# A change to a kernel

A Trainium2 kernel in raw Bass. Each change is traced through the code before it is run; then its result is given, and at the end why.

## The inputs

From the reference program:

~~~python
kernel_name = 'mk_recurrent_d1_jaxref_r4_c70a21'
~~~

The reference program's inputs, by name, type and shape:

~~~text
L0_attn_x: float32 [4, 1024, 256]
L0_attn_W_q: float32 [256, 256]
L0_attn_W_k: float32 [256, 256]
L0_attn_W_v: float32 [256, 256]
L0_attn_W_o: float32 [256, 256]
L0_ffn_wqkv: float32 [2, 256, 1536]
L0_ffn_q_scale: float32 [2, 64]
L0_ffn_k_scale: float32 [2, 64]
L0_ffn_wo: float32 [2, 512, 256]
L0_ffn_ln_g: float32 [2, 256]
L0_ffn_ln_b: float32 [2, 256]
L0_ffn_w1: float32 [2, 256, 1364]
L0_ffn_b1: float32 [2, 1364]
L0_ffn_w2: float32 [2, 682, 256]
L0_ffn_b2: float32 [2, 256]
~~~

## The kernel

This version passes the check below. Parts that the changes do not touch are left out, as marked.

~~~python
import numpy as np
import concourse.bass as bass
from concourse import mybir
from contextlib import ExitStack
F32 = mybir.dt.float32
F32R = mybir.dt.float32r
BF16 = mybir.dt.bfloat16
ALU = mybir.AluOpType
ACT = mybir.ActivationFunctionType
AX = mybir.AxisListType
P = 128
D = 256
KD = D // P
BATCH, SEQ = 4, 1024
TOK = BATCH * SEQ
TILES = TOK // P
TPB = SEQ // P
SUP = 4
SUPERS = TILES // SUP
ST_ROWS = BATCH * (SEQ + 1)
CH, CD = 16, 16
GH = 4
CG = CH // GH
CS = CD ** -0.5
VW = 32
PAIRS = [(0, 0), (0, 1), (0, 2), (1, 0), (1, 1), (2, 0)]
SHIFT_ROW = len(PAIRS) * CD
SROWS = SHIFT_ROW + 2
SLOTS = 3
LOADS = 2 * len(PAIRS) + 1
LAYERS = 2
LH, LD = 8, 64
INNER = LH * LD
KI = INNER // P
HID = 682
HC = 6
QK_SCALE = 8.0
NEG = -1e30
WHOLE = HID // P
# ... lines 40 to 42 left out
ONE = 1
# ... lines 44 to 52 left out
    qs, ks, vin, _, _ = K.stacks
# ... lines 54 to 61 left out
        sb = lambda n, s, d: c.enter_context(nc.sbuf_tensor(n, s, d))
        ps = lambda n, s, d: c.enter_context(nc.psum_tensor(n, s, d))
        mine = []
        def sem(name):
            mine.append(c.enter_context(nc.semaphore(name)))
            return mine[-1]
        wst = sb("p1_wst", [P, KD, 768], F32)
        whi = sb("p1_whi", [P, KD, 768], F32R)
        wlo = sb("p1_wlo", [P, KD, 768], F32R)
# ... lines 71 to 76 left out
        thi = sb("p1_thi", [P, 2, KD, SUP * P], F32R)
        tlo = sb("p1_tlo", [P, 2, KD, SUP * P], F32R)
# ... lines 79 to 81 left out
        pT = ps("p1_pT", [P, KD, 512], F32)
        pQ = ps("p1_pQ", [P, 4, 512], F32)
        pV = ps("p1_pV", [P, 2, 2, D], F32)
        w_loaded, w_hi, w_split, masked = sem("p1_w_loaded"), sem("p1_w_hi"), sem("p1_w_split"), sem("p1_masked")
        x_loaded = [sem(f"p1_x_loaded{i}") for i in range(2)]
# ... lines 87 to 90 left out
        t_ready, t_hi, t_lo = sem("p1_t_ready"), sem("p1_t_hi"), sem("p1_t_lo")
# ... lines 92 to 98 left out
        block = c.enter_context(nc.Block())
        def steps(e, first, step):
            first()
            with e.Fori(0, SUPERS // 2 - 1) as it:
                for j in range(2):
                    step(it * 2 + j, j, it, False)
            step(SUPERS - 2, 0, SUPERS // 2 - 1, False)
            step(SUPERS - 1, 1, SUPERS // 2 - 1, True)
# ... lines 107 to 132 left out
            def step(s, j, it, final):
                store_xn(s, j, it)
                if not final and not (isinstance(s, int) and s >= SUPERS - 2):
                    sp.dma_start(xin[:, j], x_t[s + 2]).then_inc(x_loaded[j], 16)
                rest_of(s, j, it)
# ... lines 138 to 153 left out
            def step(s, j, it, final):
                if not final:
                    rstd_of(s + 1, 1 - j)
                for g in range(CG):
                    pool.wait_ge(part1, ONE + s * CG + g + 1)
                    pool.tensor_tensor(parts[:, g, 2], rest[:, g], parts[:, g, 1],
                                       ALU.subtract).then_inc(part2, 1)
# ... lines 161 to 177 left out
        def _(act):
            act.wait_ge(w_loaded, ONE + 32)
            act.activation(whi[:, :, :], wst[:, :, :], ACT.Copy).then_inc(w_hi, 1)
            def hi_of(s, j):
                act.wait_ge(t_ready, ONE + s + 1)
                act.activation(thi[:, j], pT[:, :, :], ACT.Copy).then_inc(t_hi, 1)
            def step(s, j, it, final):
                for g in range(CG):
                    u = s * CG + g
                    act.wait_ge(q_ready, ONE + u + 1)
                    act.wait_ge(part_stored[g], ONE + s * 16)
                    act.activation(parts[:, g, 0], pQ[:, g], ACT.Copy).then_inc(part0, 1)
                    act.wait_ge(rest_ready, ONE + CG + u + 1)
                    act.activation(parts[:, g, 1], rest[:, g], ACT.Copy).then_inc(part1, 1)
                    if g == CG - 2 and not final:
                        hi_of(s + 1, 1 - j)
            steps(act, lambda: hi_of(0, 0), step)
# ... lines 195 to 214 left out
            def lo_of(s, j):
                dve.wait_ge(t_hi, ONE + s + 1)
                dve.tensor_tensor(tlo[:, j], pT[:, :, :], thi[:, j].bitcast(F32), ALU.subtract).then_inc(t_lo, 1)
# ... lines 218 to 318 left out
        sb = lambda n, s, d: c.enter_context(nc.sbuf_tensor(n, s, d))
        ps = lambda n, s, d: c.enter_context(nc.psum_tensor(n, s, d))
        mine = []
        def sem(name):
            mine.append(c.enter_context(nc.semaphore(name)))
            return mine[-1]
# ... lines 325 to 337 left out
        pO = ps("ca_pO", [P, 512], F32)
# ... lines 339 to 347 left out
        block = c.enter_context(nc.Block())
# ... lines 349 to 374 left out
            def step(n, u, it, started, more):
                for i, k in enumerate(DIAGONAL):
                    if i == SPREAD_AT and more:
                        spread(u + 1, it)
                    for pair in range(2):
                        p = pr[:, k % 2, pair, :, 0:P]
                        pool.wait_ge(p_ready, ONE + 2 + n * 2 * NSTEP + 2 * k + pair + 1)
                        pool.sem_inc(K.passed, 1)
                        pool.affine_select(out=p, in_=p, compare_op=ALU.is_ge, fill=0.0, base=0,
                                           pattern=[[0, 2], [1, P]], channel_multiplier=-1).then_inc(cut, 1)
# ... lines 385 to 403 left out
            def step(n, u, it, started, more):
                at, _ = plan(started, more)
                if n and n - 1 + SLOTS < ITERS:
                    sp.wait_ge(s_ready, ONE + n * 2 * NSTEP)
                    load(n - 1 + SLOTS, (u - 1) % SLOTS)
                for job, kind, half in sum(at, []):
                    if kind == "out":
                        store(n - half, half, n * RJ + job + 1)
                    elif kind == "shift":
                        place_shift((u + 1) % SLOTS, n * RJ + job + 1)
# ... lines 414 to 511 left out
            def step(n, u, it, started, more):
                for k in range(NSTEP):
                    q0, w = span(k)
                    for pair in range(2):
                        act.wait_ge(s_ready, ONE + n * 2 * NSTEP + 2 * k + pair + 1)
                        act.wait_ge(pv_done, ONE + n * NSTEP + max(k - 1, 0))
                        act.activation(pr[:, k % 2, pair, :, 0:w], pS[:, pair, :, 0:w], ACT.Exp,
                                       scale=CS).then_inc(p_ready, 1)
                    if k == 0 and started:
                        copy_out(n - 1, 1)
                    if k == TPB // 2:
                        copy_out(n, 0)
# ... lines 524 to 591 left out
def load_h(sp, F, layer, X, s, j):
    r0 = (2 * layer + 1) * ST_ROWS + s * SUP * P + s * SUP // TPB + 1
    for cols, first in ((slice(0, P), r0), (slice(P, D), r0 - 1)):
        sp.dma_start(F.hh[:, j, :, cols], X[bass.ds(first, SUP * P), cols].rearrange("(n p) d -> p n d", p=P))\
          .then_inc(F.sems["h_loaded"][j], 16)
def score_place(h):
    return 2 * (h // 4) + h % 2, h // 2 % 2
def phase_window(nc, K, W, F, layer, X, wqkv, wo, qk_scales, w1):
    NW = TILES
# ... lines 601 to 603 left out
    base, masks = K.base, K.masks
    S = W.sems
    g0 = layer * NW
    def steps(e, step):
        with e.Fori(0, NW // 4 - 1) as it:
            for j in range(4):
                step(it * 4 + j, j, it)
        for j in range(4):
            step(NW - 4 + j, j, NW // 4 - 1)
# ... lines 613 to 621 left out
    with nc.Block() as block:
# ... lines 623 to 653 left out
            def step(w, j, it):
                if isinstance(w, int) and w == NW - 4:
                    start_feed()
                sp.wait_ge(S["x1_ready"], ONE + 2 + g0 + w + 1)
                sp.dma_start(X[bass.ds(stage_row(2 * layer + 1, w), P), :], x1[:, j % 2])\
                  .then_inc(S["x1_stored"][j % 2], 16)
                nxt = ahead(w, j, it, 4)
                if nxt:
                    load(*nxt)
# ... lines 663 to 667 left out
        def _(pool):
# ... lines 669 to 679 left out
            def add(w, j, it):
# ... lines 681 to 701 left out
            def step(w, j, it):
                nxt = ahead(w, j, it, 2)
                if nxt:
                    pool.wait_ge(S["pn_ready"], ONE + 2 * (g0 + w) + 2)
                rope(nxt)
            steps(pool, step)
        @block.scalar
        def _(act):
            act.dma_start(scales[:, :, :], qk_scales[layer][None].broadcast_to([P, 4, LD])).then_inc(S["w_loaded"], 16)
            act.dma_start(wo_st[:, :, :], wo[layer].rearrange("(k p) n -> p k n", p=P)).then_inc(S["w_loaded"], 16)
            def turned(w, j, it):
# ... lines 713 to 721 left out
            def exps(w, j, it, hf):
                act.wait_ge(S["max_ready"], ONE + 2 * (g0 + w) + hf + 1)
                for h in range(4 * hf, 4 * hf + 4):
                    bank, slot = score_place(h)
# ... lines 726 to 790 left out
        def _(dve):
            def split(i, lo, st, hi):
                dve.wait_ge(S["w_hi"], ONE + 4 * layer + i + 1)
                dve.tensor_tensor(lo, st, hi.bitcast(F32), ALU.subtract).then_inc(S["w_split"], 1)
            def lo_of(w, j, it):
                dve.wait_ge(S["t_hi"], ONE + g0 + w + 1)
                dve.tensor_tensor(tlo[:, j % 2], pX[:, 3, 0:D].rearrange("p (k t) -> p k t", k=KD),
                                  thi[:, j % 2].bitcast(F32), ALU.subtract).then_inc(S["t_lo"], 1)
# ... lines 799 to 884 left out
        def _(pe):
# ... lines 886 to 891 left out
            def project(w, j, it):
                pe.wait_ge(S["t_lo"], ONE + g0 + w + 1)
                for z in range(3):
# ... lines 895 to 908 left out
                    terms = [(t, m, k) for k in range(KD) for t, m in ((thi, qkv_hi), (thi, qkv_lo), (tlo, qkv_hi))]
# ... lines 910 to 933 left out
            def attend(w, j, it):
                last = min(w + 3, NW) if isinstance(w, int) else w + 3
# ... lines 936 to 955 left out
            def turn_k(w, j, it):
                last = min(w + 2, NW) if isinstance(w, int) else w + 2
# ... lines 958 to 963 left out
            def turn_q(w, j, it):
                last = min(w + 2, NW) if isinstance(w, int) else w + 2
# ... lines 966 to 969 left out
            def output(w, j, it):
                pe.wait_ge(S["ot_hi"], ONE + g0 + w + 1)
                terms = [(oth, m, k) for k in range(KI) for m in (wo_hi, wo_lo)] + [(otl, wo_hi, k) for k in range(KI)]
# ... lines 973 to 978 left out
            def score(w, j, it, hf):
# ... lines 980 to 984 left out
                for c in (2 * hf, 2 * hf + 1):
                    for r in range(2):
                        rows = slice(r * LD, (r + 1) * LD)
                        bank, slot = score_place(2 * c + r)
# ... lines 989 to 1001 left out
            pe.wait_ge(S["w_split"], ONE + 4 * layer + 4)
            pe.sem_inc(K.passed, 1)
            def step(w, j, it):
                a1, a2, a3 = (ahead(w, j, it, n) for n in (1, 2, 3))
                if a2:
                    project(*a2)
                attend(w, j, it)
                if a3:
                    turn_h(*a3)
                if a1:
                    score(*a1, 0)
# ... lines 1013 to 1019 stand in the diff
    (w2_st, w2_hi, w2_lo, b1a, b1g, lng, lnb, b2t, hh, xr, stt, mv, ve, rstd, hn, hf, thi, tlo, gl, af,
     ahi, alo, xb, x2, pT, pH, pO) = F.tensors
# ... lines 1022 to 1037 stand in the diff
        half = slice(3 * P * part, (3, WHOLE)[part] * P)
        return w[:, :, 0:TAIL_COL].rearrange("p k (z c) -> p k z c", z=2)[:, :, :, half]
    with nc.Block() as block:
        @block.sync
        def _(sp):
            def load(dst, src, columns=False, sem="w_loaded"):
                sp.dma_start(dst, src, allow_slow_non_contiguous=columns).then_inc(S[sem], 16)
            def row(stage, s):
                return stage * ST_ROWS + s * N + s * SUP // TPB + 1
            load(lng[:, :], ln_g[layer].rearrange("(k p) -> p k", p=P), True, sem="ln_loaded")
            load(lnb[:, :], ln_b[layer].rearrange("(k p) -> p k", p=P), True, sem="ln_loaded")
# ... lines 1049 to 1059 left out
            def load_x(s, j):
                sp.dma_start(xr[:, j], X[bass.ds(row(2 * layer + 1, s), N), :].rearrange("(n p) d -> p n d", p=P))\
                  .then_inc(S["x_loaded"][j], 16)
            def store(s, j):
                sp.wait_ge(S["x2_ready"], ONE + 2 + SUP * (g0 + s + 1))
                sp.dma_start(X[bass.ds(row(2 * layer + 2, s), N), :].rearrange("(n p) d -> p n d", p=P), x2[:, j])\
                  .then_inc(S["x2_stored"][j], 16)
            load_x(0, 0)
# ... lines 1068 to 1073 stand in the diff
                    load_h(sp, F, layer, X, s + 2, j)
                store(s - 1, 1 - j)
                if within(s, 1) is not None:
                    sp.wait_ge(S["xb_ready"], ONE + g0 + s)
                    load_x(s + 1, 1 - j)
            steps(sp, step)
            for j in range(2):
                sp.wait_ge(S["x2_stored"][j], ONE + (layer + 1) * (NS // 2) * 16)
            sp.sem_inc(K.passed, 1)
        @block.gpsimd
        def _(pool):
# ... lines 1085 to 1096 left out
            def low(s, j, ch):
                u = (g0 + s) * HC + ch
                pool.wait_ge(S["a_hi"], ONE + u + 1)
                pool.tensor_tensor(alo[:, j, ch], af[:, ch % 2], ahi[:, j, ch].bitcast(F32), ALU.subtract)\
                    .then_inc(S["a_lo"], 1)
            rstd_of(0, 0)
            rstd_of(1, 1)
            def body(s, j, it):
                for ch in range(WHOLE):
                    low(s, j, ch)
                    if ch == 1 and within(s, 2) is not None:
                        rstd_of(s + 2, j)
            body(0, 0, 0)
# ... lines 1110 to 1119 stand in the diff
            for part in range(3):
                act.activation(chunks_of(w1_hi, part), chunks_of(w1_st, part), ACT.Copy).then_inc(S["w_hi"], 1)
            def turned(s, j):
                act.wait_ge(S["t_ready"], ONE + g0 + s + 1)
                act.wait_ge(S["t_lo"], ONE + g0 + s)
                for k in range(KD):
                    ins = act.activation(hf[:, k], pT[:, k], ACT.Identity, bias=lnb[:, k:k + 1], scale=lng[:, k:k + 1])
                    ins.then_inc(S["hf_ready"], 1)
                act.wait_ge(S["hf_ready"], ONE + KD * (g0 + s + 1))
                act.activation(thi[:, j], hf[:, :, :], ACT.Copy).then_inc(S["t_hi"], 1)
            def gelus(s, j, midway=lambda: None):
                for ch in range(HC):
                    if ch == HC // 2:
                        midway()
                    u = (g0 + s) * HC + ch
                    act.wait_ge(S["g_ready"], ONE + u + 1)
                    act.wait_ge(S["act_ready"], ONE + u + 1)
                    rows = slice(0, P) if ch < WHOLE else slice(GATE_ROW, GATE_ROW + TAIL)
                    act.activation(gl[rows, ch % 2], pH[rows, ch % 2, 1], ACT.Gelu, bias=b1g[rows, ch:ch + 1])\
# ... lines 1139 to 1144 stand in the diff
            act.activation(w2_hi[:, :, :], w2_st[:, :, :], ACT.Copy).then_inc(S["w_hi"], 1)
            gelus(0, 0, lambda: turned(1, 1))
            def step(s, j, it):
                if within(s, 1) is not None:
# ... lines 1149 to 1155 stand in the diff
                dve.wait_ge(S["h_loaded"][j], ONE + (layer * (NS // 2) + it + 1) * 32)
                for n in range(SUP):
                    dve.bn_stats(stt[:, j, n], hh[:, j, n]).then_inc(S["stats"], 1)
                dve.wait_ge(S["stats"], ONE + (g0 + s) * SUP + SUP)
                dve.sem_inc(K.passed, 1)
# ... lines 1161 to 1168 left out
            def lo_of(s, j):
                dve.wait_ge(S["t_hi"], ONE + g0 + s + 1)
                dve.tensor_tensor(tlo[:, j], hf[:, :, :], thi[:, j].bitcast(F32), ALU.subtract).then_inc(S["t_lo"], 1)
            def gated(s, j, ch):
# ... lines 1173 to 1175 left out
                if ch < WHOLE:
                    dve.scalar_tensor_tensor(af[:, ch % 2], pH[:, ch % 2, 0], b1a[:, ch:ch + 1], gl[:, ch % 2],
                                             ALU.add, ALU.mult).then_inc(S["act_ready"], 1)
                else:
                    rows = slice(GATE_ROW, GATE_ROW + TAIL)
                    for row0 in (0, GATE_ROW):
                        ins = dve.scalar_tensor_tensor(af[row0:row0 + TAIL, ch % 2], pH[0:TAIL, ch % 2, 1],
                                                       b1a[rows, ch:ch + 1], gl[rows, ch % 2], ALU.add, ALU.mult)
                    ins.then_inc(S["act_ready"], 1)
            def tail_low(s, j):
                u = (g0 + s) * HC + WHOLE
                rows = slice(GATE_ROW, GATE_ROW + TAIL)
# ... lines 1188 to 1201 stand in the diff
                    if within(s, 2) is not None:
                        if ch == 2:
# ... lines 1204 to 1209 stand in the diff
                dve.wait_ge(S["w_hi"], ONE + 4 * layer + part + 1)
                dve.tensor_tensor(chunks_of(w1_lo, part), chunks_of(w1_st, part), chunks_of(w1_hi, part).bitcast(F32),
                                  ALU.subtract).then_inc(S["w_split"], 1)
# ... lines 1213 to 1218 left out
            dve.wait_ge(S["w_hi"], ONE + 4 * layer + 4)
            dve.tensor_tensor(w2_lo[:, :, :], w2_st[:, :, :], w2_hi[:, :, :].bitcast(F32), ALU.subtract)\
               .then_inc(S["w_split"], 1)
# ... lines 1222 to 1228 left out
            tail_low(0, 0)
            def step(s, j, it):
                if within(s, 1) is not None:
# ... lines 1232 to 1237 stand in the diff
        def _(pe):
# ... lines 1239 to 1244 stand in the diff
                ins.then_inc(S["t_ready"], 1)
            def up(s, j, midway=lambda: None):
                pe.wait_ge(S["t_lo"], ONE + g0 + s + 1)
                for ch in range(HC):
# ... lines 1249 to 1251 left out
                    pe.wait_ge(S["act_ready"], ONE + u + 1)
                    for half in range(2) if ch < WHOLE else (1,):
                        col = half * HA + ch * P if ch < WHOLE else TAIL_COL
                        cols = slice(col, col + P)
                        terms = [(m, t, k) for k in range(KD) for m, t in ((w1_hi, thi), (w1_hi, tlo), (w1_lo, thi))]
                        for i, (m, t, k) in enumerate(terms):
# ... lines 1258 to 1265 stand in the diff
                    ts = slice(n * P, (n + 1) * P)
                    terms = [(t, m, ch) for ch in range(WHOLE) for t, m in ((ahi, w2_hi), (ahi, w2_lo), (alo, w2_hi))]
                    terms += [(ahi, w2_hi, WHOLE), (ahi, w2_lo, WHOLE)]
                    for i, (t, m, ch) in enumerate(terms):
# ... lines 1270 to 1275 stand in the diff
                pe.wait_ge(S["w_split"], ONE + 4 * layer + 3)
                turn(1, 1)
            up(0, 0, midway)
            pe.wait_ge(S["w_split"], ONE + 4 * layer + 4)
            pe.sem_inc(K.passed, 1)
            def step(s, j, it):
# ... lines 1282 to 1420 stand in the diff
    sems.update({n: [c.enter_context(nc.semaphore(f"{prefix}{n}{i}")) for i in range(k)] for n, k in rings.items()})
    return sems
def start_at_one(e, sems):
    for s in sems:
        for x in (s if isinstance(s, list) else [s]):
            e.sem_inc(x, ONE)
# ... lines 1427 to 1434 stand in the diff
        sb("xt", [P, 4, D], F32), sb("hs", [P, 4, P], F32),
        sb("thi", [P, 2, KD, P], F32R), sb("tlo", [P, 2, KD, P], F32R),
        sb("qk", [P, 2, 2 * INNER], F32), sb("sq", [P, 2 * INNER], F32),
# ... lines 1438 to 1440 left out
        sb("v", [P, 4, INNER], F32), sb("kt", [P, KI, 2, P], F32), sb("qt", [P, KI, P], F32),
        sb("sm", [P, LH, 2 * P], F32), sb("nmax", [P, LH], F32), sb("sums", [P, LH], F32), sb("rsum", [P, LH], F32),
        sb("pe", [P, LH, 2 * P], F32), sb("pn", [P, LH, 2 * P], F32), sb("pt", [P, 4, 512], F32),
# ... lines 1444 to 1451 stand in the diff
        sb("b1a", [P, HC], F32), sb("b1g", [P, HC], F32), sb("lng", [P, KD], F32), sb("lnb", [P, KD], F32),
        sb("b2t", [P, D], F32), F.hh, sb("xr", [P, 2, SUP, D], F32),
        sb("stt", [P, 2, SUP, 6], F32), sb("mv", [P, 2, SUP, 2], F32), sb("ve", [P, 2, SUP], F32),
        sb("rstd", [P, 2, SUP], F32), sb("hn", [P, 2, SUP, D], F32), sb("hf", [P, KD, N], F32),
        sb("thi", [P, 2, KD, N], F32R), sb("tlo", [P, 2, KD, N], F32R), sb("gl", [P, 2, N], F32),
# ... lines 1457 to 1462 stand in the diff
        X = nc.dram_tensor("X", [(2 * LAYERS + 1) * ST_ROWS, D], F32, kind="Internal").ap()
        QKP = nc.dram_tensor("QKP", [BATCH * CG, P, 3, SEQ], BF16, kind="Internal").ap()
        VA = nc.dram_tensor("VA", [BATCH, CG, P, TPB, GH * CD], F32, kind="Internal").ap()
        AO = nc.dram_tensor("AO", [TOK, D], F32, kind="Internal").ap()
        K = Named()
        K.passed = c.enter_context(nc.semaphore("passed"))
        K.ident = sb("ident", [P, P], F32)
        K.identb = sb("identb", [P, P], BF16)
        K.mhalf = sb("mhalf", [P, 2 * LH], F32)
        K.zeros = sb("zeros", [(2 * LAYERS + 1) * BATCH, D], F32)
        K.masks = sb("masks", [P, 3, 2 * P], F32)
        K.base = sb("base", [P, TPB, 4, LD], F32)
        WS = semaphores(c, nc, "w_", (
# ... lines 1476 to 1478 left out
            "pt_first", "pt_last", "kt_ready", "kt_copied", "qt_ready", "qt_copied", "ot_ready", "ot_hi", "ot_lo",
            "tc_ready", "qkn_ready", "s_ready", "wo_ready"), {"qkv_loaded": 3, "x_loaded": 4, "x1_stored": 2})
        FS = semaphores(c, nc, "f_", (
# ... lines 1482 to 1488 stand in the diff
        K.zeroed = zeroed = c.enter_context(nc.semaphore("zeroed"))
        with nc.Block() as block:
            @block.gpsimd
            def _(pool):
                pool.memset(K.mhalf[:, :], -0.5)
                pool.memset(K.zeros[:, :], 0.0).then_inc(made, 1)
                pool.wait_ge(made, 1)
                pool.memset(K.ident[:, :], 0.0).then_inc(made, 1)
                pool.memset(K.identb[:, :], 0.0).then_inc(made, 1)
                pool.wait_ge(made, 3)
                for t in (K.ident, K.identb):
                    pool.affine_select(out=t[:, :], in_=t[:, :], compare_op=ALU.not_equal, fill=1.0,
                                       base=0, pattern=[[-1, P]], channel_multiplier=1).then_inc(made, 1)
            @block.sync
            def _(sp):
                sp.dma_start(K.base[:, :, :, :], tables).then_inc(zeroed, 16)
                sp.wait_ge(made, 1)
                sp.dma_start(X.rearrange("(g r) d -> g r d", r=SEQ + 1)[:, 0, :], K.zeros[:, :]).then_inc(zeroed, 16)
        with ExitStack() as c1:
            K.stacks = (c1.enter_context(nc.sbuf_tensor("ca_qs", [SROWS, SLOTS, GH, SEQ], BF16)),
                        c1.enter_context(nc.sbuf_tensor("ca_ks", [SROWS, SLOTS, GH, SEQ], BF16)),
                        c1.enter_context(nc.sbuf_tensor("ca_vin", [P, SLOTS, TPB, GH * CD], F32)),
                        c1.enter_context(nc.sbuf_tensor("ca_va", [P, SLOTS, TPB, GH * VW], F32)),
                        [c1.enter_context(nc.semaphore(f"ca_loaded{i}")) for i in range(SLOTS)])
            phase_project(nc, K, x, X, QKP, VA, wqk, wv)
            phase_causal(nc, K, QKP, VA, AO)
        with ExitStack() as c2:
            sb2 = lambda n, s, d: c2.enter_context(nc.sbuf_tensor(n, s, d))
# ... lines 1517 to 1532 stand in the diff
    inv = (f(1) / f(10000) ** (half / f(LD))).astype(f)
    t = np.arange(SEQ, dtype=f)
    freqs = t[:, None] * inv[None, :]
    base = ((half + f(0.4 * LD)) / f(1.4 * LD)).astype(f)
# ... lines 1537 to 1565 left out
~~~

## The check

Each version is built for the chip and then run in the instruction-level simulator with its race detector on. The run must end, and the outputs must be finite and agree with the reference within bounds. A version can fail by a data race, a semaphore race, a deadlock, NaN or inf, wrong values, a read of memory that it has not written, or a refusal by the build. The simulator fills memory that was never written with NaN and refuses most reads of bytes that still belong to an earlier tile.

## Change 1, to the kernel above

~~~diff
--- before.py
+++ after.py
@@ -1013,7 +1013,7 @@
                     score(*a1, 1)
                 output(w, j, it)
             steps(pe, step)
-def phase_feed(nc, K, W, F, layer, X, ln_g, ln_b, b1, w2, b2):
+def phase_feed(nc, K, W, F, layer, X, ln_g, ln_b, b1, w2, b2, AO, x, woc, out):
     NS = SUPERS
     N = SUP * P
     HA = WHOLE * P
@@ -1022,16 +1022,26 @@
     w1_st, w1_hi, w1_lo = W.weights
     S = F.sems
     g0 = layer * NS
+    closing = layer == LAYERS - 1
+    O = F.closing
+    L = NS - 1
+    a = [w1_st[:, j, 0:SUP * D].rearrange("p (n d) -> p n d", n=SUP) for j in range(2)]
+    by_tile = lambda t, n: t[:, n // 2, n % 2 * D:(n % 2 + 1) * D]
+    gate = [w1_st[:, :, SUP * D:SUP * D + N], gl]
+    spare = K.base[:, :, :, :].rearrange("p t f d -> p (t f d)").rearrange("p (z n d) -> p z n d", z=2, n=SUP)
+    xi = [spare[:, 0], hh[:, 1]]
+    prod = [spare[:, 1], af]
+    wo_st = w2_st[:, 0:KD]
+    res = [w2_st[:, KD:KD + SUP], xr[:, 0]]
+    last = lambda s: int(s == L)
+    a_hi = lambda s: [thi[:, 0, k] if s == L else alo[:, k, HC - 1] for k in range(KD)]
+    a_lo = lambda s: [tlo[:, 0, k] if s == L else O.lo[:, k] for k in range(KD)]
+    tiles = lambda d: d.rearrange("(s n p) d -> s p n d", n=SUP, p=P)
     def steps(e, step):
-        with e.Fori(0, NS // 2 - 2) as it:
-            step(it * 2 + 1, 1, it)
-            step(it * 2 + 2, 0, it + 1)
-        step(NS - 3, 1, NS // 2 - 2)
-        step(NS - 2, 0, NS // 2 - 1)
-        step(NS - 1, 1, NS // 2 - 1)
-        step(NS, 0, NS // 2)
+        for s in range(1, NS + 1):
+            step(s, s % 2, s // 2)
     def within(s, n):
-        return None if isinstance(s, int) and s + n >= NS else s + n
+        return None if s + n >= NS else s + n
     def chunks_of(w, part):
         if part == 2:
             return w[:, :, TAIL_COL:TAIL_COL + P]
@@ -1068,6 +1078,42 @@
             load_x(1, 1)
             sp.wait_ge(S["hn_ready"], ONE + g0 + 1)
             load_h(sp, F, layer, X, 2, 0)
+            def load_a(s):
+                sp.dma_start(a[s % 2], tiles(AO)[s]).then_inc(O.a_loaded[s % 2], 16)
+            def load_xi(s):
+                sp.dma_start(xi[last(s)], tiles(x)[s]).then_inc(O.xi_loaded, 16)
+            def finished(s):
+                sp.wait_ge(O.res_ready, ONE + s + 1)
+                sp.dma_start(tiles(out)[s], res[0]).then_inc(O.stored, 16)
+                if s + 1 < L:
+                    load_xi(s + 1)
+            def closing_step(s, j, it):
+                if within(s, 2) is not None:
+                    sp.wait_ge(S["hn_ready"], ONE + g0 + s + 1)
+                    load_h(sp, F, layer, X, s + 2, j)
+                if within(s, 1) is not None:
+                    sp.wait_ge(S["xb_ready"], ONE + g0 + s)
+                    load_x(s + 1, 1 - j)
+                if s >= 3:
+                    finished(s - 3)
+                if s >= 2 and s < NS:
+                    sp.wait_ge(O.turned, ONE + s - 2 + 1)
+                    load_a(s)
+            if closing:
+                sp.wait_ge(S["w_split"], ONE + 4 * layer + 4)
+                sp.dma_start(wo_st, woc.rearrange("(k p) n -> p k n", p=P)).then_inc(O.wo_loaded, 16)
+                load_a(0)
+                load_a(1)
+                load_xi(0)
+                steps(sp, closing_step)
+                sp.wait_ge(S["hn_ready"], ONE + g0 + NS)
+                load_xi(L)
+                finished(L - 1)
+                for n in range(SUP):
+                    sp.wait_ge(O.res_ready, ONE + L + n + 1)
+                    sp.dma_start(tiles(out)[L][:, n], res[1][:, n]).then_inc(O.stored, 16)
+                sp.wait_ge(O.stored, ONE + (L + SUP) * 16)
+                return
             def step(s, j, it):
                 if within(s, 2) is not None:
                     sp.wait_ge(S["hn_ready"], ONE + g0 + s + 1)
@@ -1110,10 +1156,19 @@
             def step(s, j, it):
                 if within(s, 0) is not None:
                     body(s, j, it)
+            def gated_sum(s):
+                pool.wait_ge(O.xi_loaded, ONE + (s + 1) * 16)
+                pool.wait_ge(O.prod_ready, ONE + (s + 1) * SUP)
+                pool.wait_ge(O.stored, ONE + s * 16)
+                pool.tensor_tensor(res[0], prod[0], xi[0], ALU.add).then_inc(O.res_ready, 1)
             def whole(s, j, it):
                 add_b2(s - 1, 1 - j, it - 1 + j)
+                if closing and s >= 3:
+                    gated_sum(s - 3)
                 step(s, j, it)
             steps(pool, whole)
+            if closing:
+                gated_sum(L - 1)
         @block.scalar
         def _(act):
             act.wait_ge(S["w1_loaded"], ONE + (layer + 1) * 4 * 16)
@@ -1139,6 +1194,18 @@
                        .then_inc(S["gelu_done"], 1)
                     act.wait_ge(S["act_ready"], ONE + 2 + u + 1)
                     act.activation(ahi[:, j, ch], af[:, ch % 2], ACT.Copy).then_inc(S["a_hi"], 1)
+                    if closing and ch == HC // 2 and s >= 2:
+                        attended(s - 2)
+            def attended(s):
+                act.wait_ge(O.turned, ONE + s + 1)
+                for k in range(KD):
+                    ins = act.activation(a_hi(s)[k], pT[:, k], ACT.Copy)
+                ins.then_inc(O.hi, 1)
+            def silus(s):
+                act.wait_ge(S["x2_ready"], ONE + 2 + SUP * (g0 + s + 1))
+                act.wait_ge(O.prod_ready, ONE + s * SUP)
+                act.activation(gate[0], x2[:, s % 2].rearrange("p (k n) d -> p k (n d)", k=KD), ACT.Silu)\
+                   .then_inc(O.gate_ready, 1)
             act.wait_ge(S["ln_loaded"], ONE + (layer + 1) * 2 * 16)
             turned(0, 0)
             act.wait_ge(S["w_loaded"], ONE + (layer + 1) * 8 * 16)
@@ -1149,7 +1216,19 @@
                     turned(s + 1, 1 - j)
                 if within(s, 0) is not None:
                     gelus(s, j)
+                if closing and s == 1:
+                    act.wait_ge(O.wo_loaded, ONE + 16)
+                    act.activation(O.wo_hi[:, :, :], wo_st, ACT.Copy).then_inc(O.wo_split, 1)
+                if closing and s == NS:
+                    attended(s - 2)
+                    attended(L)
+                if closing and s >= 2:
+                    silus(s - 2)
             steps(act, step)
+            if closing:
+                for n in range(SUP):
+                    act.wait_ge(S["x2_ready"], ONE + 2 + SUP * (g0 + L) + n + 1)
+                    act.activation(by_tile(gate[1], n), x2[:, L % 2, n], ACT.Silu).then_inc(O.gate_ready, 1)
         @block.vector
         def _(dve):
             def moments(s, j, it):
@@ -1188,14 +1267,48 @@
                 dve.wait_ge(S["a_hi"], ONE + u + 1)
                 dve.tensor_tensor(ahi[rows, j, WHOLE], af[rows, WHOLE % 2], ahi[rows, j, WHOLE].bitcast(F32),
                                   ALU.subtract).then_inc(S["tail_lo"], 1)
+            def attended_lo(s):
+                dve.wait_ge(O.hi, ONE + s + 1)
+                for k in range(KD):
+                    ins = dve.tensor_tensor(a_lo(s)[k], pT[:, k], a_hi(s)[k].bitcast(F32), ALU.subtract)
+                ins.then_inc(O.lo_ready, 1)
+            def gated_output(s, n):
+                if n == 0:
+                    dve.wait_ge(O.gate_ready, ONE + s + 1)
+                    dve.wait_ge(O.res_ready, ONE + s)
+                dve.wait_ge(O.ao_ready, ONE + s * SUP + n + 1)
+                dve.tensor_tensor(prod[0][:, n], pO[:, n % 2, D:2 * D], by_tile(gate[0], n), ALU.mult)\
+                   .then_inc(O.prod_ready, 1)
+            def closing_tile(n):
+                dve.wait_ge(O.gate_ready, ONE + L + n + 1)
+                dve.wait_ge(O.ao_ready, ONE + L * SUP + n + 1)
+                dve.tensor_tensor(by_tile(prod[1], n), pH[:, n // 2, n % 2, 0:D], by_tile(gate[1], n), ALU.mult)\
+                   .then_inc(O.prod_ready, 1)
+                dve.wait_ge(O.prod_ready, ONE + L * SUP + n + 1)
+                if n == 0:
+                    dve.wait_ge(O.xi_loaded, ONE + NS * 16)
+                    dve.wait_ge(O.res_ready, ONE + L)
+                dve.tensor_tensor(res[1][:, n], by_tile(prod[1], n), xi[1][:, n], ALU.add).then_inc(O.res_ready, 1)
             def residual(s, j, it):
                 dve.wait_ge(S["xb_ready"], ONE + g0 + s + 1)
-                dve.wait_ge(S["x2_stored"][j], ONE + (layer * (NS // 2) + it) * 16)
+                if closing:
+                    dve.wait_ge(O.gate_ready, ONE + max(s - 1, 0))
+                else:
+                    dve.wait_ge(S["x2_stored"][j], ONE + (layer * (NS // 2) + it) * 16)
                 for n in range(SUP):
                     if n == SUP - 1 and within(s, 1) is not None:
                         tail_low(s + 1, 1 - j)
+                    if closing and s == L and n == SUP - 1:
+                        gated_output(s - 1, n)
+                        closing_tile(0)
+                        closing_tile(1)
                     dve.wait_ge(S["o_ready"], ONE + (g0 + s) * SUP + n + 1)
                     dve.tensor_tensor(x2[:, j, n], pO[:, n % 2, 0:D], xb[:, j, n], ALU.add).then_inc(S["x2_ready"], 1)
+                    if closing and s >= 1 and (s < L or n < SUP - 1):
+                        gated_output(s - 1, n)
+                if closing and s == L:
+                    closing_tile(2)
+                    closing_tile(3)
             def body(s, j, it):
                 for ch in range(HC):
                     gated(s, j, ch)
@@ -1204,6 +1317,8 @@
                             moments(s + 2, j, it + 1)
                         elif ch == 3:
                             normalise(s + 2, j, it + 1)
+                    if closing and ch == WHOLE - 1 and s >= 2:
+                        attended_lo(s - 2)
             moments(0, 0, 0)
             normalise(0, 0, 0)
             for part in range(3):
@@ -1232,6 +1347,13 @@
                     lo_of(s + 1, 1 - j)
                 if within(s, 0) is not None:
                     body(s, j, it)
+                if closing and s == 1:
+                    dve.wait_ge(O.wo_split, ONE + 1)
+                    dve.tensor_tensor(O.wo_lo[:, :, :], wo_st, O.wo_hi[:, :, :].bitcast(F32), ALU.subtract)\
+                       .then_inc(O.wo_split, 1)
+                if closing and s == NS:
+                    attended_lo(s - 2)
+                    attended_lo(L)
                 residual(s - 1, 1 - j, it - 1 + j)
             steps(dve, step)
         @block.tensor
@@ -1239,6 +1361,8 @@
             def turn(s, j):
                 pe.wait_ge(S["hn_ready"], ONE + g0 + s + 1)
                 pe.wait_ge(S["hf_ready"], ONE + KD * (g0 + s))
+                if closing and s >= 4:
+                    pe.wait_ge(O.lo_ready, ONE + s - 3)
                 for k in range(KD):
                     for n in range(SUP):
                         ins = pe.transpose(pT[:, k, n * P:(n + 1) * P], hn[:, j, n, k * P:(k + 1) * P], K.ident[:, :])
@@ -1258,8 +1382,36 @@
                             ins = pe.matmul(pH[:, ch % 2, half], m[:, k, cols], t[:, j, k], start=i == 0,
                                             stop=i == len(terms) - 1)
                     ins.then_inc(S["g_ready"], 1)
+            def turn_a(s):
+                pe.wait_ge(O.a_loaded[s % 2], ONE + (s // 2 + 1) * 16)
+                pe.wait_ge(S["hf_ready"], ONE + KD * (g0 + min(s + 4, NS)))
+                pe.wait_ge(O.lo_ready, ONE + s)
+                for k in range(KD):
+                    for n in range(SUP):
+                        ins = pe.transpose(pT[:, k, n * P:(n + 1) * P], a[s % 2][:, n, k * P:(k + 1) * P], K.ident[:, :])
+                ins.then_inc(O.turned, 1)
+            def attend(s, n):
+                pe.wait_ge(O.lo_ready, ONE + s + 1)
+                if s == L:
+                    pe.wait_ge(S["act_ready"], ONE + 2 + (g0 + NS) * HC)
+                    bank = pH[:, n // 2, n % 2, 0:D]
+                else:
+                    pe.wait_ge(O.prod_ready, ONE + max(s * SUP + n - 1, 0))
+                    bank = pO[:, n % 2, D:2 * D]
+                ts = slice(n * P, (n + 1) * P)
+                hi, lo = a_hi(s), a_lo(s)
+                terms = [(t[k], m, k) for k in range(KD) for t, m in ((hi, O.wo_hi), (hi, O.wo_lo), (lo, O.wo_hi))]
+                for i, (t, m, k) in enumerate(terms):
+                    ins = pe.matmul(bank, t[:, ts], m[:, k], start=i == 0, stop=i == len(terms) - 1)
+                ins.then_inc(O.ao_ready, 1)
             def down(s, j):
                 for n in range(SUP):
+                    if closing and s == L and n == 1:
+                        turn_a(L)
+                    if closing and s == L and n == SUP - 1:
+                        attend(s - 1, n)
+                        for i in range(SUP):
+                            attend(L, i)
                     pe.wait_ge(S["a_lo"], ONE + (g0 + s) * WHOLE + WHOLE)
                     pe.wait_ge(S["tail_lo"], ONE + g0 + s + 1)
                     pe.wait_ge(S["x2_ready"], ONE + (g0 + s) * SUP + n + 1)
@@ -1270,6 +1422,10 @@
                         ins = pe.matmul(pO[:, n % 2, 0:D], t[:, j, ch, ts], m[:, ch], start=i == 0,
                                         stop=i == len(terms) - 1)
                     ins.then_inc(S["o_ready"], 1)
+                    if closing and s == 1 and n == 0:
+                        pe.wait_ge(O.wo_split, ONE + 2)
+                    if closing and s >= 1 and (s < L or n < SUP - 1):
+                        attend(s - 1, n)
             turn(0, 0)
             pe.wait_ge(S["w_split"], ONE + 4 * layer + 1)
             def midway():
@@ -1282,139 +1438,10 @@
                 if within(s, 1) is not None:
                     turn(s + 1, 1 - j)
                 if within(s, 0) is not None:
-                    up(s, j)
+                    up(s, j, lambda: turn_a(s - 2) if closing and s >= 2 else None)
+                elif closing:
+                    turn_a(s - 2)
                 down(s - 1, 1 - j)
-            steps(pe, step)
-def phase_output(nc, K, AO, X, x, wo, out):
-    with ExitStack() as c:
-        sb = lambda n, s, d: c.enter_context(nc.sbuf_tensor(n, s, d))
-        ps = lambda n, s, d: c.enter_context(nc.psum_tensor(n, s, d))
-        mine = []
-        def sem(name):
-            mine.append(c.enter_context(nc.semaphore(name)))
-            return mine[-1]
-        wst = sb("p3_wst", [P, KD, D], F32)
-        whi = sb("p3_whi", [P, KD, D], F32R)
-        wlo = sb("p3_wlo", [P, KD, D], F32R)
-        a = sb("p3_a", [P, 2, SUP, D], F32)
-        f = sb("p3_f", [P, 2, SUP, D], F32)
-        xi = sb("p3_x", [P, 2, SUP, D], F32)
-        thi = sb("p3_thi", [P, 2, KD, SUP * P], F32R)
-        tlo = sb("p3_tlo", [P, 2, KD, SUP * P], F32R)
-        gate = sb("p3_gate", [P, 2, SUP, D], F32)
-        prod = sb("p3_prod", [P, 2, SUP, D], F32)
-        res = sb("p3_res", [P, 2, SUP, D], F32)
-        pT = ps("p3_pT", [P, KD, 512], F32)
-        pO = ps("p3_pO", [P, 2, 2, D], F32)
-        w_loaded, w_hi, w_split = sem("p3_w_loaded"), sem("p3_w_hi"), sem("p3_w_split")
-        a_loaded = [sem(f"p3_a_loaded{i}") for i in range(2)]
-        f_loaded = [sem(f"p3_f_loaded{i}") for i in range(2)]
-        x_loaded = [sem(f"p3_x_loaded{i}") for i in range(2)]
-        stored = [sem(f"p3_stored{i}") for i in range(2)]
-        t_ready, t_hi, t_lo = sem("p3_t_ready"), sem("p3_t_hi"), sem("p3_t_lo")
-        o_ready, prod_ready, gate_ready, res_ready = (
-            sem("p3_o_ready"), sem("p3_prod_ready"), sem("p3_gate_ready"), sem("p3_res_ready"))
-        tiles = lambda d: d.rearrange("(s n p) d -> s p n d", n=SUP, p=P)
-        block = c.enter_context(nc.Block())
-        def steps(e, step):
-            with e.Fori(0, SUPERS // 2 - 1) as it:
-                for j in range(2):
-                    step(it * 2 + j, j, it, True)
-            step(SUPERS - 2, 0, SUPERS // 2 - 1, True)
-            step(SUPERS - 1, 1, SUPERS // 2 - 1, False)
-        @block.sync
-        def _(sp):
-            def load_a(s, j):
-                sp.dma_start(a[:, j], tiles(AO)[s]).then_inc(a_loaded[j], 16)
-            def load_f(s, j):
-                r0 = 2 * LAYERS * ST_ROWS + s * SUP * P + s // 2 + 1
-                sp.dma_start(f[:, j], X[bass.ds(r0, SUP * P), :].rearrange("(n p) d -> p n d", p=P))\
-                  .then_inc(f_loaded[j], 16)
-            def load_x(s, j):
-                sp.dma_start(xi[:, j], tiles(x)[s]).then_inc(x_loaded[j], 16)
-            load_a(0, 0)
-            sp.dma_start(wst[:, :, :], wo.rearrange("(k p) n -> p k n", p=P)).then_inc(w_loaded, 16)
-            load_a(1, 1)
-            for s in range(2):
-                load_f(s, s)
-                load_x(s, s)
-            def step(s, j, it, more):
-                ahead = not (isinstance(s, int) and s + 2 >= SUPERS)
-                if ahead:
-                    sp.wait_ge(t_ready, ONE + s + 1)
-                    load_a(s + 2, j)
-                    sp.wait_ge(gate_ready, ONE + s + 1)
-                    load_f(s + 2, j)
-                sp.wait_ge(res_ready, ONE + s + 1)
-                sp.dma_start(tiles(out)[s], res[:, j]).then_inc(stored[j], 16)
-                if ahead:
-                    load_x(s + 2, j)
-            steps(sp, step)
-            for j in range(2):
-                sp.wait_ge(stored[j], ONE + 16 * SUPERS // 2)
-        @block.scalar
-        def _(act):
-            act.wait_ge(w_loaded, ONE + 16)
-            act.activation(whi[:, :, :], wst[:, :, :], ACT.Copy).then_inc(w_hi, 1)
-            def hi_of(s, j):
-                act.wait_ge(t_ready, ONE + s + 1)
-                act.activation(thi[:, j], pT[:, :, :], ACT.Copy).then_inc(t_hi, 1)
-            hi_of(0, 0)
-            def step(s, j, it, more):
-                if more:
-                    hi_of(s + 1, 1 - j)
-                act.wait_ge(f_loaded[j], ONE + (it + 1) * 16)
-                act.wait_ge(prod_ready, ONE + 2 * s)
-                act.activation(gate[:, j], f[:, j], ACT.Silu).then_inc(gate_ready, 1)
-            steps(act, step)
-        @block.vector
-        def _(dve):
-            start_at_one(dve, mine)
-            dve.wait_ge(w_hi, ONE + 1)
-            dve.tensor_tensor(wlo[:, :, :], wst[:, :, :], whi[:, :, :].bitcast(F32), ALU.subtract).then_inc(w_split, 1)
-            def lo_of(s, j):
-                dve.wait_ge(t_hi, ONE + s + 1)
-                dve.tensor_tensor(tlo[:, j], pT[:, :, :], thi[:, j].bitcast(F32), ALU.subtract).then_inc(t_lo, 1)
-            lo_of(0, 0)
-            dve.sem_inc(prod_ready, 2)
-            def step(s, j, it, more):
-                if more:
-                    lo_of(s + 1, 1 - j)
-                dve.wait_ge(gate_ready, ONE + s + 1)
-                for v in range(2):
-                    dve.wait_ge(o_ready, ONE + 2 * s + v + 1)
-                    dve.tensor_tensor(prod[:, j, 2 * v:2 * v + 2], pO[:, v], gate[:, j, 2 * v:2 * v + 2],
-                                      ALU.mult).then_inc(prod_ready, 1)
-                dve.wait_ge(prod_ready, ONE + 2 + 2 * s + 2)
-                dve.wait_ge(stored[j], ONE + it * 16)
-                dve.wait_ge(x_loaded[j], ONE + (it + 1) * 16)
-                dve.tensor_tensor(res[:, j], prod[:, j], xi[:, j], ALU.add).then_inc(res_ready, 1)
-            steps(dve, step)
-        @block.tensor
-        def _(pe):
-            def turn(s, j, it):
-                pe.wait_ge(a_loaded[j], ONE + (it + 1) * 16)
-                pe.wait_ge(t_lo, ONE + s)
-                for k in range(KD):
-                    for n in range(SUP):
-                        ins = pe.transpose(pT[:, k, n * P:(n + 1) * P], a[:, j, n, k * P:(k + 1) * P], K.ident[:, :])
-                ins.then_inc(t_ready, 1)
-            turn(0, 0, 0)
-            pe.wait_ge(w_split, ONE + 1)
-            def step(s, j, it, more):
-                pe.wait_ge(t_lo, ONE + s + 1)
-                for n in range(SUP):
-                    v, o = n // 2, n % 2
-                    if n == 1 and more:
-                        turn(s + 1, 1 - j, it + j)
-                    if o == 0:
-                        pe.wait_ge(prod_ready, ONE + 2 * s + v + 1)
-                    ts = slice(n * P, (n + 1) * P)
-                    terms = [(t, w, k) for k in range(KD) for t, w in ((thi, whi), (thi, wlo), (tlo, whi))]
-                    for i, (t, w, k) in enumerate(terms):
-                        ins = pe.matmul(pO[:, v, o], t[:, j, k, ts], w[:, k], start=i == 0, stop=i == len(terms) - 1)
-                    if o == 1:
-                        ins.then_inc(o_ready, 1)
             steps(pe, step)
 def semaphores(c, nc, prefix, names, rings):
     sems = {n: c.enter_context(nc.semaphore(prefix + n)) for n in names}
@@ -1427,8 +1454,8 @@
 class Named:
     pass
 def window_tensors(nc, c, W):
-    sb = lambda n, s, d: c.enter_context(nc.sbuf_tensor("w_" + n, s, d))
-    ps = lambda n, s, d: c.enter_context(nc.psum_tensor("w_" + n, s, d))
+    sb = lambda n, s, d: c.enter_context(nc.sbuf_tensor(W.name + n, s, d))
+    ps = lambda n, s, d: c.enter_context(nc.psum_tensor(W.name + n, s, d))
     W.tensors = (
         sb("wo_st", [P, KI, D], F32), sb("wo_hi", [P, KI, D], F32R), sb("wo_lo", [P, KI, D], F32R),
         sb("scales", [P, 4, LD], F32), sb("tab", [P, TPB, 4, LD], F32),
@@ -1444,8 +1471,8 @@
         sb("oth", [P, INNER], F32R), sb("otl", [P, INNER], F32R), sb("x1", [P, 2, D], F32),
         ps("pX", [P, 4, 512], F32), ps("pS", [P, 4, 2, 2 * P], F32))
 def feed_tensors(nc, c, F):
-    sb = lambda n, s, d: c.enter_context(nc.sbuf_tensor("f_" + n, s, d))
-    ps = lambda n, s, d: c.enter_context(nc.psum_tensor("f_" + n, s, d))
+    sb = lambda n, s, d: c.enter_context(nc.sbuf_tensor(F.name + n, s, d))
+    ps = lambda n, s, d: c.enter_context(nc.psum_tensor(F.name + n, s, d))
     N = SUP * P
     F.tensors = (
         sb("w2_st", [P, HC, D], F32), sb("w2_hi", [P, HC, D], F32R), sb("w2_lo", [P, HC, D], F32R),
@@ -1457,6 +1484,9 @@
         sb("af", [P, 2, N], F32), sb("ahi", [P, 2, HC, N], F32R), sb("alo", [P, 2, HC, N], F32R),
         sb("xb", [P, 2, SUP, D], F32), sb("x2", [P, 2, SUP, D], F32),
         ps("pT", [P, KD, N], F32), ps("pH", [P, 2, 2, N], F32), ps("pO", [P, 2, 512], F32))
+    O = F.closing
+    O.lo = sb("ao_lo", [P, KD, N], F32R)
+    O.wo_hi, O.wo_lo = sb("woc_hi", [P, KD, D], F32R), sb("woc_lo", [P, KD, D], F32R)
 def program(nc, x, wqk, wv, woc, wqkv, wo, qk_scales, ln_g, ln_b, w1, b1, w2, b2, tables, out):
     with ExitStack() as c:
         sb = lambda n, s, d: c.enter_context(nc.sbuf_tensor(n, s, d))
@@ -1482,7 +1512,15 @@
             "w_loaded", "w1_loaded", "ln_loaded", "w_hi", "w_split", "cleared", "x2_ready", "hn_ready", "xb_ready", "mv_ready", "ve_ready",
             "rstd_ready", "act_ready", "a_hi", "a_lo", "tail_lo", "t_ready", "t_hi", "t_lo", "hf_ready", "g_ready",
             "gelu_done", "stats", "o_ready"), {"h_loaded": 2, "x_loaded": 2, "x2_stored": 2})
+        OS = Named()
+        closing_sems = [c.enter_context(nc.semaphore("o_" + n)) for n in (
+            "xi_loaded", "wo_loaded", "wo_split", "turned", "hi", "lo_ready", "gate_ready", "prod_ready", "ao_ready",
+            "res_ready", "stored", "a_loaded0", "a_loaded1")]
+        (OS.xi_loaded, OS.wo_loaded, OS.wo_split, OS.turned, OS.hi, OS.lo_ready, OS.gate_ready, OS.prod_ready,
+         OS.ao_ready, OS.res_ready, OS.stored) = closing_sems[:-2]
+        OS.a_loaded = closing_sems[-2:]
         K.starts = [(x, ONE) for sems in (WS, FS) for v in sems.values() for x in (v if isinstance(v, list) else [v])]
+        K.starts += [(x, ONE) for x in closing_sems]
         K.starts += [(WS["kt_copied"], 1), (WS["exp_done"], 2), (WS["x1_ready"], 2), (WS["ot_lo"], 2),
                      (WS["qt_copied"], 1), (FS["act_ready"], 2), (FS["x2_ready"], 2)]
         made = c.enter_context(nc.semaphore("made"))
@@ -1517,16 +1555,16 @@
             weights = (sb2("big_st", [P, KD, 2 * HC * P], F32), sb2("big_hi", [P, KD, 2 * HC * P], F32R),
                        sb2("big_lo", [P, KD, 2 * HC * P], F32R))
             W, F = Named(), Named()
-            W.weights, W.sems, F.sems = weights, WS, FS
+            W.weights, W.sems, F.sems, F.closing = weights, WS, FS, OS
             F.hh = sb2("f_hh", [P, 2, SUP, D], F32)
-            with nc.Fori(0, LAYERS) as layer:
+            for layer in range(LAYERS):
+                W.name, F.name = ("w_", "wb_")[layer], ("f_", "fb_")[layer]
                 with ExitStack() as cw:
                     window_tensors(nc, cw, W)
                     phase_window(nc, K, W, F, layer, X, wqkv, wo, qk_scales, w1)
                 with ExitStack() as cf:
                     feed_tensors(nc, cf, F)
-                    phase_feed(nc, K, W, F, layer, X, ln_g, ln_b, b1, w2, b2)
-        phase_output(nc, K, AO, X, x, woc, out)
+                    phase_feed(nc, K, W, F, layer, X, ln_g, ln_b, b1, w2, b2, AO, x, woc, out)
 def rotary_tables():
     f = np.float32
     half = np.arange(0, LD, 2, dtype=f)
~~~

### Trace

1. The diff, hunk by hunk.
 - `phase_feed` takes AO, x, woc, out. `closing` is true for layer 1. Aliases: `a` on `w1_st`, `gate` on `w1_st` columns 1024..1535 and `gl`, `spare` on `K.base`, `xi` on `spare[:,0]` and `hh[:,1]`, `prod` on `spare[:,1]` and `af`, `wo_st` and `res[0]` on `w2_st`, `res[1]` on `xr[:,0]`, `a_hi` on `thi[:,0]` or `alo[:,k,5]`, `a_lo` on `tlo[:,0]` or `O.lo`.
 - `steps` is unrolled, s = 1..8.
 - SP: closing loads and stores. Pool: `gated_sum`. ACT: `attended`, `silus`. DVE: `attended_lo`, `gated_output`, `closing_tile`. PE: `turn_a`, `attend`.
 - `phase_output` is removed; pools get per-layer names; 13 semaphores are added; the layer loop becomes a Python loop.

2. Shapes. `w1_st` is [128, 2, 1536]; `0:SUP*D` = 0:1024 gives [4,256]; `gate[0]` is 1024..1535 over both k, [128,2,512]. `by_tile(t,n)` takes k = n//2 and 256 columns. The Silu input `x2` rearranged to [2,512] matches. `spare`: 8*4*64 = 2048 = 2*4*256. `res[0]` = `w2_st[:,2:6]`, [128,4,256]; `wo_st` = chunks 0..1. All agree.

3. PSUM: `pT` 2 banks, `pH` 4, `pO` 2, total 8. `attend` uses `pO[:, n%2, 256:512]`, the same bank as the down group in 0:256. Does `start` of one clear the other's partial sum? PE runs whole groups in program order: down(s,n), then attend(s-1,n). Each group is complete before the next starts, and the PSUM page says `first_mm` clears bits and not data, so a finished sum stays readable.

4. Bank conflict in `pO` between PE and DVE. DVE on tile n: residual reads `pO[:,n%2,0:D]` after o_ready, while PE may be running attend(s-1,n) in the same bank. The attend waits: `O.lo_ready` and `O.prod_ready >= ONE + s*SUP+n-1`. Neither waits for x2_ready of tile n. So is there a PE write against a DVE read of one bank? In down(s, j), `ins.then_inc(S["o_ready"], 1)` precedes `attend(s - 1, n)`, with s >= 1. DVE waits `o_ready >= ONE+(g0+s)*SUP+n+1`, met as soon as the down group ends; then it reads `pO[:, n % 2, 0:D]` while PE writes `pO[:, n % 2, D:2 * D]`. Attend's own waits for s = 1, n = 0: wo_split 3, lo_ready 2, prod_ready 1. None holds it for the residual read.

5. Can another wait hold it? For tile n = 1 in down(1): the next PE group waits x2_ready (g0+s)*SUP+n+1, which with its initial 2 means n-1 tiles done; that guards the same parity, one tile pair back. For attend(0,1): prod_ready >= ONE + 0. No line in attend names x2_ready. DVE order is residual add n, then gated_output n. `gated_output` waits ao_ready, but that comes after the add. So the add of tile n and the attend of tile n are unordered.

6. Does the passing code allow such an overlap elsewhere? The previous `phase_output` had `pO` [P,2,2,D], bank v with two tiles; there o_ready came on o == 1, after both tiles of the bank, and `if o == 0` waited prod_ready for the bank's last reader. That code kept PE and DVE apart by bank. `pS[..]` and `pH[:, ch%2, half]` have 512-float halves, a bank each. Here the two users share a 2 KiB bank, [P, 2, 512] F32. The PSUM page of the Trainium skill says that any two engines on one bank × quadrant collide, disjoint columns included.

7. The reverse pair: gated_output(s-1,n) reads bank n%2 after ao_ready, while PE writes down(s,n+2) in the same bank. Down(n+2) waits x2_ready for tile n (value ONE+SUP(g0+s)+n+3 against the 2 preset), whose increment is the add, preceding gated_output(n) on DVE. So down(s,2) can start while DVE reads gated_output(0). In between PE does down(1), attend(1), and attend(n=1) waits prod_ready >= ONE + s*SUP+0, attend(n=2) waits +1 and so on. That is one tile behind: attend(1) with max(s*4+0,0) is met before prod tile 0; attend(2) demands prod tile 0, but down(2) precedes attend(2). So this second pair is also open.

8. Is the first one certain in the simulator? On PE, down group n ends, then attend's six matmuls of 256 columns are queued at once when lo_ready stands. DVE wakes on o_ready if it has no backlog. In down(1) n = 0, DVE must already be past tail_low and at the wait, while attend(0,0) waits wo_split 2, from earlier DVE work. lo_ready for s = 0: DVE's `attended_lo(0)` sits in body(2) at ch == 4, before residual(1). PE's step(2) runs up(2), then down(1), so it is likely met by then. Both are likely ready; a detector of ordering reports regardless of timing if it tracks banks. Timing also makes the overlap likely.

9. Other places. `K.base` reuse: who reads it last? In phase_window (left out lines); SP writes xi[0] after `w_split`, inside a later Block, and a new Block separates the phases. `a` on `w1_st`: loads wait w_split ONE+4*layer+4, after the third split has read `w1_st`. `wo_st` likewise follows the w2 split, increment 4. `res[0]` overlays `w2_st` chunks 2..5, written by gated_sum(0) much later. ACT's reads of `w2_st` precede the split.

10. `alo[:,k,HC-1]`: is chunk 5 used? `low` runs ch < WHOLE = 5, and down's tail terms use only `ahi[...WHOLE]`. Free. `attended(s)` overwrites it per s: attend(s-1) of the previous round precedes PE's turn_a via program order, since down(s-1) follows up(s). In step s, turn_a(s-2) is inside up(s); the attends of s-3 were in down(s-2), earlier on PE, and `O.turned` fires after them. Closed.

11. `prod[0]` rewritten at n == 0 after res_ready >= ONE+s; gated_sum(s-1) has read it. `gate[0]`: silus waits prod_ready ONE+s*SUP, all earlier reads. x2 reuse: residual(s) waits gate_ready ONE+max(s-1,0), so x2 of s-2 has been read. `pT`: turn(s>=4) waits lo_ready s-3, i.e. attended_lo(s-4); turn(s+1) in step s+1-1 follows turn_a(s-3). For turn(4) in step 3, turn_a(0) was in step 2 and lo_ready 2 (=ONE+0+1), but the wait is `ONE + 4 - 3` = 2. Met exactly. Closed.

12. Deadlock at the end: in down(7), PE turn_a(7) at n == 1 needs lo_ready ONE+7, from attended_lo(6) at s == NS before residual; ACT attended(6), attended(7) follow turned 7 and 8. turn_a(7) comes after down(7,0) and attend(6,0), whose lo_ready need is 8 = attended_lo(6). DVE then waits in attended_lo(7) for O.hi 9, which needs turn_a(7); attend(6,0) waits prod_ready 1+max(24-1,0) = 24, from residual(6). No cycle. `down(7,1)` waits x2_ready for the preset 2 only. Closed. SP's `finished(s-3)` at step s waits Pool's gated_sum(s-3), in whole(s): Pool must pass add_b2(s-1), needing load_x(s-1), issued earlier. prod_ready ONE+(s-2)*4 comes from residual(s-2) in DVE step s-1. No cycle.

13. Weighing: values, lifetimes and counts close at the traced places. The riskiest access is the shared `pO` bank, where step 4 finds no line ordering attend's write with the residual's read and step 7 finds a second open pair. If the detector works on bytes alone, disjoint columns would let it through; the skill's bank rule counts against that. The forecast is a PSUM bank conflict in the closing layer.

Verdict before the run: it fails with a data race (chance of passing: 42 in 100).

### Result

The version failed with a data race.

~~~text
PsumBankConflict: PSUM bank conflict (core 0): DVE READ(fb_pO) and the earlier PE WRITE(fb_pO) both use PSUM bank 6, partitions 0-31, and nothing orders them: the earlier instruction is PE instruction #9593 and engine DVE is only synchronized with PE instructions through #9587.
Prior Instruction I-20558 :  PE Matmult out=[dt.float32@fb_pO_set+256:[[1024, 128], [1, 256]]] in=[dt.float32r@fb_woc_hi_set+256:[[512, 128], [1, 256]], dt.float32r@fb_ao_lo_set+512:[[1024, 128], [1, 128]]] start_tensor_calc=False stop_tensor_calc=True tile_size=(128, 128) tile_position=(0, 0)  update:S[o_ao_ready]++1
Current Instruction I-19831 : DVE TensorTensor wait:S[f_o_ready]>=38 out=[dt.float32@fb_x2_set+1024:[[2048, 128], [1, 256]]] in=[dt.float32@fb_pO_set:[[1024, 128], [1, 256]], dt.float32@fb_xb_set+1024:[[2048, 128], [1, 256]]] op=AluOpType.add  update:S[f_x2_ready]++1
~~~

## Trying a fix

Steps 4, 5 and 7 found it: o_ready >= 38 is residual(1), tile 0, reading bank 6 beside attend(0,0), through PE #9593. Both directions need ordering, including down(L,3). Separately, load_xi(L) can overlap load_xi(L-1) on xi_loaded, making gated_sum(L-1)'s wait ambiguous; SP must wait between them.

~~~diff
--- before.py
+++ after.py
@@ -1108,4 +1108,5 @@
                 steps(sp, closing_step)
                 sp.wait_ge(S["hn_ready"], ONE + g0 + NS)
+                sp.wait_ge(O.xi_loaded, ONE + L * 16)
                 load_xi(L)
                 finished(L - 1)
@@ -1303,4 +1304,6 @@
                         closing_tile(0)
                         closing_tile(1)
+                    if closing and s >= 1 and (s < L or n < SUP - 1):
+                        dve.wait_ge(O.ao_ready, ONE + (s - 1) * SUP + n + 1)
                     dve.wait_ge(S["o_ready"], ONE + (g0 + s) * SUP + n + 1)
                     dve.tensor_tensor(x2[:, j, n], pO[:, n % 2, 0:D], xb[:, j, n], ALU.add).then_inc(S["x2_ready"], 1)
@@ -1416,4 +1419,7 @@
                     pe.wait_ge(S["tail_lo"], ONE + g0 + s + 1)
                     pe.wait_ge(S["x2_ready"], ONE + (g0 + s) * SUP + n + 1)
+                    if closing and s >= 1:
+                        read = L * SUP if s == L and n == SUP - 1 else max((s - 1) * SUP + n - 1, 0)
+                        pe.wait_ge(O.prod_ready, ONE + read)
                     ts = slice(n * P, (n + 1) * P)
                     terms = [(t, m, ch) for ch in range(WHOLE) for t, m in ((ahi, w2_hi), (ahi, w2_lo), (alo, w2_hi))]
~~~

Each residual read now follows the attend in its bank, and each down group follows the product read two tiles back; down(7,3) waits for all 28 ordinary products. The new waits count only work placed earlier on the other engine, so no cycle appears. The xi_loaded wait separates the last two loads. The remaining risk is another overlap or aliasing fault in the closing layer that the first failure hid, perhaps through a left-out line. Chance of passing: 77 in 100.

The patched version passed the check.

The pass confirms the bank ordering in both directions; the patch cures the reported fault (not run on a chip). It gives up overlap between one engine's access to a `pO` bank and the other's, which the bank rule forbids anyway. The `xi_loaded` wait is not proven: no message named that semaphore and no run tested the hunk alone. From the code it is a needed order, since the last two loads share one count.

## Why change 1 failed

The Trainium skill's PSUM page decides it: two engines on one bank and quadrant collide whatever the columns, and a VectorE read that meets a TensorE write mostly returns wrong data, so results on a chip would be harmed where they overlap in time. Before the change only `down` wrote `pO`: `o_ready` ordered its write before the add, and `x2_ready` ordered the add before the next group in that bank.

The trace in hindsight. The forecast was right. Steps 4 and 5 decided it; step 7's second pair is real in the code, though no message reported it, and the patched version orders it.

Step 12 errs: "`down(7,1)` waits x2_ready for the preset 2 only". The wait is 1 + 15 * 4 + 2 = 63 against a start of 3, so 60 adds must be done, through `residual(6)`. Those precede on DVE, so no cycle follows.

Step 8's "waits wo_split 2" is a wait for 3, as step 4 had. Step 6's "512-float halves, a bank each" does not hold for the window's `pS`: `[P, 4, 2, 2 * P]` puts two slots of 256 floats in one bank.

The trace did not weigh `xi_loaded`. `gated_sum(6)` waits for 1 + 7 * 16 = 113, while `load_xi(7)` is issued with nothing that waits for `load_xi(6)` to land. Its increments are ordered neither after that wait nor after the increments it counts.

Step 9 on `K.base`, and step 12 on `add_b2`, rest on left-out lines. Step 13's doubt about a bytes-only detector is settled: the check goes by bank.

To carry over. When a change puts a second matmul group into the free columns of a PSUM bank that another engine drains, check that every access of the bank by that engine, old and new, is ordered with every PE write to the same bank and 32-partition quadrant, not just with the write of its own columns.
